# A change to a kernel

A Trainium2 kernel in Tile for eight cores. Each change is traced through the code before it is run; then its result is given, and at the end why.

## The inputs

From the reference program:

~~~python
kernel_name = 'mk_cond_resid_d2_seqx_r2_6880ef'
~~~

The reference program's inputs, by name, type and shape, before any split over the cores:

~~~text
x: bfloat16 [2, 2048, 512]
cond_1024: bfloat16 [2, 512]
L0_cond_W1: bfloat16 [512, 512]
L0_cond_b1: bfloat16 [512]
L0_cond_W2: bfloat16 [512, 512]
L0_cond_b2: bfloat16 [512]
L1_cond_W_z: bfloat16 [512, 512]
L1_cond_U_z: bfloat16 [512, 512]
L1_cond_C_z: bfloat16 [512, 512]
L1_cond_b_z: bfloat16 [512]
L1_cond_W_r: bfloat16 [512, 512]
L1_cond_U_r: bfloat16 [512, 512]
L1_cond_C_r: bfloat16 [512, 512]
L1_cond_b_r: bfloat16 [512]
L1_cond_W: bfloat16 [512, 512]
L1_cond_U: bfloat16 [512, 512]
L1_cond_C: bfloat16 [512, 512]
L1_cond_b: bfloat16 [512]
~~~

## The kernel

This version passes the check below.

~~~python
from concourse import mybir, bass
from concourse.libnrt import PhysicalAddress, get_dma_mask_from_physical, logical_to_physical_core_id
from concourse.masks import make_identity
AF = mybir.ActivationFunctionType
ALU = mybir.AluOpType
F32 = mybir.dt.float32
F16 = mybir.dt.float16
B16 = mybir.dt.bfloat16
GROUPS = [list(range(8))]
NSWEEP = 8
L = 4
def input_shard_spec():
    return {}
def _to_rank0(arm):
    rank = arm.logical % 8
    dst = logical_to_physical_core_id(arm.logical - rank, arm.node_id_4)
    mask = get_dma_mask_from_physical(arm.pa.phys, dst)
    return rank, PhysicalAddress.from_phys(dst, node_id=arm.node_id_4), mask
def kernel(tc, ins, outs):
    nc = tc.nc
    out = outs[0]
    pid = nc.partition_id()
    with tc.sbuf_pool(name="const", bufs=1) as cp, tc.sbuf_pool(name="work", bufs=3) as wp, tc.psum_pool(
        name="ps", bufs=1
    ) as pp:
        def bank(i, shape, dt=F32):
            return pp.tile(shape, dt, name=f"bank{i}", tag=f"b{i}")
        warm = cp.tile([128, 1], F32, name="warm")
        nc.vector.memset(warm[:], 0.0)
        nc.scalar.activation(warm[:], warm[:], AF.Sigmoid)
        ident = cp.tile([128, 128], B16, name="ident")
        make_identity(nc, ident[:])
        w1 = cp.tile([128, 4, 512], B16, name="w1")
        w2 = cp.tile([128, 4, 512], B16, name="w2")
        nc.sync.dma_start(out=w1[:], in_=ins["L0_cond_W1"].rearrange("(o p) i -> p o i", p=128))
        cond = cp.tile([2, 512], B16, name="cond")
        nc.scalar.dma_start(out=cond[:], in_=ins["cond_1024"][:, :])
        bias_names = ["L0_cond_b1", "L0_cond_b2", "L1_cond_b_r", "L1_cond_b", "L1_cond_b_z"]
        braw = cp.tile([20, 128], B16, name="braw")
        for i, n in enumerate(bias_names):
            nc.scalar.dma_start(out=braw[4 * i : 4 * i + 4, :], in_=ins[n].rearrange("(m p) -> m p", p=128))
        nc.sync.dma_start(out=w2[:], in_=ins["L0_cond_W2"].rearrange("(o p) i -> p o i", p=128))
        xs = cp.tile([128, 4, 512], B16, name="xs")
        idx = (pid % 2) * 4 + pid // 2
        xv = ins["x"].rearrange("b (q p j) f -> (b q) p (j f)", q=4, p=128)
        nc.sync.dma_start(out=xs[:].rearrange("p j f -> p (j f)"), in_=xv[bass.ds(idx, 1), :, :].rearrange("a p f -> (a p) f"))
        W, U, CC = {}, {}, {}
        suffix = {"r": "_r", "h": "", "z": "_z"}
        for g in ("z", "h", "r"):
            s = suffix[g]
            W[g] = cp.tile([128, 4, 512], B16, name=f"W{g}")
            CC[g] = cp.tile([128, 4, 512], B16, name=f"C{g}")
            U[g] = cp.tile([128, 4, 512], B16, name=f"U{g}")
            nc.sync.dma_start(out=CC[g][:], in_=ins[f"L1_cond_C{s}"].rearrange("(k p) m -> p k m", p=128))
            nc.sync.dma_start(out=W[g][:], in_=ins[f"L1_cond_W{s}"].rearrange("(k p) m -> p k m", p=128))
        for g in ("r", "z", "h"):
            nc.sync.dma_start(out=U[g][:], in_=ins[f"L1_cond_U{suffix[g]}"].rearrange("(k p) m -> p k m", p=128))
        ps = bank(6, [128, 512], B16)
        for k in range(4):
            nc.tensor.transpose(ps[:, 2 * k : 2 * k + 2], cond[:, k * 128 : (k + 1) * 128], ident[:2, :2])
        nc.tensor.transpose(ps[:, 8:28], braw[:], ident[:20, :20])
        cT = cp.tile([128, 4, 2], B16, name="cT")
        bT = cp.tile([128, 5, 4], F32, name="bT")
        nc.vector.tensor_copy(cT[:].rearrange("p a b -> p (a b)"), ps[:, 0:8])
        nc.vector.tensor_copy(bT[:].rearrange("p a b -> p (a b)"), ps[:, 8:28])
        def transposed(w, nm, bi):
            wt = cp.tile([128, 4, 512], B16, name=nm)
            for i in range(4):
                p_ = bank(bi[i % 2], [128, 512], B16)
                for o in range(4):
                    nc.tensor.transpose(p_[:, o * 128 : (o + 1) * 128], w[:, o, i * 128 : (i + 1) * 128], ident[:])
                if i % 2:
                    nc.vector.tensor_copy(wt[:, i, :], p_[:])
                else:
                    nc.scalar.copy(wt[:, i, :], p_[:])
            return wt
        def small_mm(wt, rhs, p_):
            for m in range(4):
                for k in range(4):
                    nc.tensor.matmul(p_[:, 2 * m : 2 * m + 2], wt[:, k, m * 128 : (m + 1) * 128], rhs[:, k, :], start=(k == 0), stop=(k == 3))
        def biased(p_, row, nm):
            o = cp.tile([128, 4, 2], F32, name=nm)
            nc.vector.tensor_tensor(o[:], p_[:].rearrange("p (m b) -> p m b", b=2), bT[:, row, :].unsqueeze(2).to_broadcast([128, 4, 2]), op=ALU.add)
            return o
        bsel = pid % 2
        with tc.high_priority():
            w1T = transposed(w1, "w1T", (0, 1))
            p_ = bank(7, [128, 8])
            small_mm(w1T, cT, p_)
            hpre = biased(p_, 0, "hpre")
            hsg = cp.tile([128, 4, 2], F32, name="hsg")
            nc.scalar.activation(hsg[:], hpre[:], AF.Sigmoid)
            h1 = cp.tile([128, 4, 2], B16, name="h1")
            nc.vector.tensor_mul(h1[:], hsg[:], hpre[:])
            w2T = transposed(w2, "w2T", (2, 3))
            p_ = bank(7, [128, 8])
            small_mm(w2T, h1, p_)
            gpre = biased(p_, 1, "gpre")
            gate2 = cp.tile([128, 4, 2], F32, name="gate2")
            nc.scalar.activation(gate2[:], gpre[:], AF.Sigmoid)
            nc.vector.tensor_scalar_add(gate2[:], gate2[:], 2.0)
            gme = cp.tile([128, 4], F32, name="gme")
            nc.vector.tensor_copy(gme[:].unsqueeze(2), gate2[:, :, bass.ds(bsel, 1)])
        x1f = cp.tile([128, 4, 4, 128], F32, name="x1f")
        x1b = cp.tile([128, 4, 512], B16, name="x1b")
        xps = []
        for m in range(4):
            p_ = bank((4, 5, 6, 0)[m], [128, 512], B16)
            xps.append(p_)
            for j in range(4):
                nc.tensor.transpose(p_[:, j * 128 : (j + 1) * 128], xs[:, j, m * 128 : (m + 1) * 128], ident[:])
            if m % 2:
                nc.vector.tensor_scalar(x1b[:, m, :], p_[:], gme[:, m : m + 1], None, op0=ALU.mult)
            else:
                nc.scalar.activation(x1b[:, m, :], p_[:], AF.Copy, scale=gme[:, m : m + 1])
        vme, P = {}, {}
        nb = 0
        for g in ("z", "h", "r"):
            p_ = bank(7, [128, 8])
            small_mm(CC[g], cT, p_)
            v2 = biased(p_, {"r": 2, "h": 3, "z": 4}[g], f"v2{g}")
            vme[g] = cp.tile([128, 4], F32, name=f"vme{g}")
            nc.vector.tensor_copy(vme[g][:].unsqueeze(2), v2[:, :, bass.ds(bsel, 1)])
            P[g] = cp.tile([128, 4, 2, 4, 64], B16, name=f"P{g}")
            for m in range(4):
                p_ = bank((1, 2, 3)[nb % 3], [128, 512])
                nb += 1
                for k in range(4):
                    nc.tensor.matmul(p_[:], W[g][:, k, m * 128 : (m + 1) * 128], x1b[:, k, :], start=(k == 0), stop=(k == 3))
                dst = P[g][:, :, :, m, :]
                src = p_[:].rearrange("p (j s c) -> p j s c", j=4, s=2)
                if m % 2:
                    nc.vector.tensor_scalar(dst, src, vme[g][:, m : m + 1], None, op0=ALU.add)
                else:
                    nc.scalar.activation(dst, src, AF.Identity, bias=vme[g][:, m : m + 1])
            if g == "z":
                for m in range(4):
                    nc.vector.tensor_scalar(x1f[:, :, m, :], xps[m][:].rearrange("p (j t) -> p j t", j=4), gme[:, m : m + 1], None, op0=ALU.mult)
        S = [[cp.tile([128, 4, 66], F16, name=f"S{s}{i}") for i in range(2)] for s in range(2)]
        Ax = [cp.tile([128, 4, 66], F16, name=f"Ax{s}") for s in range(2)]
        Bx = [cp.tile([128, 4, 66], F32, name=f"Bx{s}") for s in range(2)]
        for s in range(2):
            nc.gpsimd.memset(Ax[s][:], 0.0)
            nc.gpsimd.memset(Bx[s][:], 0.0)
        carr = [cp.tile([128, 10, 4], F16, name=f"carr{k}") for k in range(NSWEEP - 2)]
        csend = [cp.tile([128, 4], F16, name=f"csend{k}") for k in range(NSWEEP - 2)]
        for t in carr:
            nc.gpsimd.memset(t[:, 0:2, :], 0.0)
        every = cp.tile([128, 8, 4, 512], B16, name="every")
        nc.gpsimd.memset(every[:], 0.0)
        ycast = cp.tile([128, 4, 4, 128], B16, name="ycast")
        yt = cp.tile([128, 4, 512], B16, name="yt")
        NCAR = len(carr)
        def scan(s, nxt):
            if s == 1:
                nc.vector.tensor_copy(Bx[1][:, :, 0:1], S[0][nxt][:, :, 64:65])
            nc.vector.tensor_tensor_scan(
                S[s][nxt][:].rearrange("p m c -> p (m c)"),
                Ax[s][:].rearrange("p m c -> p (m c)"),
                Bx[s][:].rearrange("p m c -> p (m c)"),
                0.0,
                op0=ALU.mult,
                op1=ALU.add,
            )
        with tc.collective(
            replica_groups=GROUPS, shared_outs=[t[:, 2:10, :] for t in carr] + [every[:]], sems=NCAR + 4
        ) as cc:
            def send_carry(sw, nxt):
                if sw < NCAR:
                    nc.gpsimd.tensor_copy(csend[sw][:].unsqueeze(2), S[1][nxt][:, :, 64:65])
                    inc = cc.remote_dma_broadcast_einops(carr[sw][:, 2:10, :], csend[sw][:], remote_sem=cc.sems[sw], repeat="R p f -> S p R f")
                    cc.wait_inc(cc.sems[sw], inc, acquire=[carr[sw][:, 2:10, :]])
            for s in range(2):
                z = cp.tile([128, 4, 256], F16, name=f"iz{s}")
                zc = cp.tile([128, 4, 256], F16, name=f"izc{s}")
                hh = cp.tile([128, 4, 256], F16, name=f"ih{s}")
                zh = cp.tile([128, 4, 256], F16, name=f"izh{s}")
                nc.scalar.activation(z[:], P["z"][:, :, s].rearrange("p j m c -> p j (m c)"), AF.Sigmoid)
                nc.vector.tensor_scalar(zc[:], z[:], -1.0, 1.0, op0=ALU.mult, op1=ALU.add)
                nc.scalar.activation(hh[:], P["h"][:, :, s].rearrange("p j m c -> p j (m c)"), AF.Tanh)
                nc.vector.tensor_mul(zh[:], z[:], hh[:])
                a2 = cp.tile([128, 2, 256], F16, name=f"ia{s}")
                nc.gpsimd.tensor_mul(a2[:, 0], zc[:, 0], zc[:, 1])
                nc.gpsimd.tensor_mul(a2[:, 1], zc[:, 2], zc[:, 3])
                nc.gpsimd.tensor_mul(
                    Ax[s][:, :, 1:65],
                    a2[:, 0].rearrange("p (m c) -> p m c", m=4),
                    a2[:, 1].rearrange("p (m c) -> p m c", m=4),
                )
                prev = zh[:, 0]
                for j in range(1, 4):
                    t1 = wp.tile([128, 256], F16, name=f"it{s}")
                    nc.vector.tensor_mul(t1[:], zc[:, j], prev)
                    if j < 3:
                        t2 = wp.tile([128, 256], F16, name=f"iu{s}")
                        nc.vector.tensor_add(t2[:], t1[:], zh[:, j])
                        prev = t2[:]
                    else:
                        nc.vector.tensor_add(
                            Bx[s][:, :, 1:65],
                            t1[:].rearrange("p (m c) -> p m c", m=4),
                            zh[:, j].rearrange("p (m c) -> p m c", m=4),
                        )
                scan(s, 1)
            send_carry(0, 1)
            def mm(p_, g, rhs, with_p):
                if with_p is not None:
                    nc.tensor.matmul(p_[:].rearrange("p m c -> p (m c)"), ident[:], with_p.rearrange("p m c -> p (m c)"), start=True, stop=False)
                for m in range(4):
                    for k in range(4):
                        nc.tensor.matmul(
                            p_[:, m, :], U[g][:, k, m * 128 : (m + 1) * 128], rhs[:, k, :],
                            start=(with_p is None and k == 0), stop=(k == 3 and (m == 3 or with_p is None)),
                        )
            def wt(nm, dt=F16):
                return wp.tile([128, 4, 64], dt, name=nm)
            def emit_piece(j):
                p_ = bank(6 + j % 2, [128, 512], B16)
                for m in range(4):
                    nc.tensor.transpose(p_[:, m * 128 : (m + 1) * 128], ycast[:, j, m, :], ident[:])
                nc.scalar.copy(yt[:, j, :], p_[:])
            with tc.manual_schedule(engines={mybir.EngineType.PE}):
                for sw in range(1, NSWEEP):
                    last = sw == NSWEEP - 1
                    cur, nxt = sw % 2, (sw + 1) % 2
                    st = [S[s][cur][:, :, 0:64] for s in range(2)]
                    A = [None, None]
                    tl = [{}, {}]
                    for j in range(L):
                        def stage_r(s):
                            pr = bank(3 * s, [128, 4, 64])
                            mm(pr, "r", st[s], P["r"][:, j, s])
                            r = wt(f"r{s}")
                            nc.scalar.activation(r[:], pr[:], AF.Sigmoid)
                            rp = wt(f"rp{s}")
                            nc.vector.tensor_mul(rp[:], r[:], st[s])
                            tl[s]["rp"] = rp
                        def stage_z(s):
                            pz = bank(3 * s + 1, [128, 4, 64])
                            mm(pz, "z", st[s], None)
                            za = wt(f"za{s}", F32)
                            nc.vector.tensor_add(za[:], pz[:], P["z"][:, j, s])
                            zc, z = wt(f"zc{s}"), wt(f"z{s}")
                            nc.scalar.activation(zc[:], za[:], AF.Sigmoid, scale=-1.0)
                            nc.scalar.activation(z[:], za[:], AF.Sigmoid)
                            u = wt(f"u{s}")
                            nc.vector.tensor_mul(u[:], zc[:], st[s])
                            tl[s].update(z=z, zc=zc, u=u)
                            if last:
                                return
                            if j == 0:
                                A[s] = zc[:]
                            elif j < L - 1:
                                An = wt(f"A{s}")
                                nc.gpsimd.tensor_mul(An[:], A[s], zc[:])
                                A[s] = An[:]
                            else:
                                nc.gpsimd.tensor_mul(Ax[s][:, :, 1:65], A[s], zc[:])
                                t_ = wt(f"t{s}")
                                nc.gpsimd.tensor_mul(t_[:], Ax[s][:, :, 1:65], S[s][cur][:, :, 0:64])
                                ut = wt(f"ut{s}")
                                nc.gpsimd.tensor_sub(ut[:], u[:], t_[:])
                                tl[s]["ut"] = ut
                        def stage_h(s):
                            ph = bank(3 * s + 2, [128, 4, 64])
                            mm(ph, "h", tl[s]["rp"], P["h"][:, j, s])
                            hh = wt(f"hh{s}")
                            nc.scalar.activation(hh[:], ph[:], AF.Tanh)
                            zh = wt(f"zh{s}")
                            nc.vector.tensor_mul(zh[:], tl[s]["z"][:], hh[:])
                            if not last and j == L - 1:
                                nc.vector.tensor_add(Bx[s][:, :, 1:65], tl[s]["ut"][:], zh[:])
                                if s == 0:
                                    nc.gpsimd.tensor_copy(
                                        Bx[0][:, :, 0:1].rearrange("p m o -> p (m o)"),
                                        carr[sw - 1][:, bass.ds(pid, 1), :].rearrange("p o m -> p (o m)"),
                                    )
                                scan(s, nxt)
                                if s == 1:
                                    send_carry(sw, nxt)
                                return
                            pn = wt(f"pn{s}")
                            nc.vector.tensor_add(pn[:], tl[s]["u"][:], zh[:])
                            st[s] = pn[:]
                            if last:
                                sl = slice(s * 64, (s + 1) * 64)
                                nc.vector.tensor_add(ycast[:, j, :, sl], x1f[:, j, :, sl], pn[:])
                        stage_r(0)
                        stage_z(0)
                        stage_r(1)
                        if last and j > 0:
                            emit_piece(j - 1)
                        stage_h(0)
                        stage_z(1)
                        stage_h(1)
                emit_piece(3)
            order = [(j, r) for j in range(4) for r in range(8)]
            for arm in tc.SwitchCoreId([mybir.EngineType.Pool], n=128):
                rank, pa, mask = _to_rank0(arm)
                if rank == 0:
                    cc.wait_entry_barrier(synchronizes=[every[:]])
                    for j in range(4):
                        total = 0
                        for src in range(1, 8):
                            phys = logical_to_physical_core_id(arm.logical + src, arm.node_id_4)
                            total += bin(get_dma_mask_from_physical(phys, arm.pa.phys)).count("1")
                        cc.wait_inc(cc.sems[NCAR + j], total, acquire=[every[:, 1:8, j, :]])
                else:
                    for j in range(4):
                        cc.remote_dma(
                            every[:, rank, j, :], yt[:, j, :], remote_sem=cc.sems[NCAR + j],
                            pid=pa.pnc, routing_id=pa.rid, dma_engine_mask=mask,
                        )
        ov = out.rearrange("b (q p j) f -> b q p j f", q=4, p=128)
        for j in range(4):
            nc.sync.dma_start(out=ov[0, 0, :, j, :], in_=yt[:, j, :])
            ev = every[:, :, j, :].rearrange("p (q b) f -> p q b f", b=2)
            nc.sync.dma_start(out=ov[0, 1:4, :, j, :].rearrange("q p f -> p q f"), in_=ev[:, 1:4, 0, :])
            nc.scalar.dma_start(out=ov[1, :, :, j, :].rearrange("q p f -> p q f"), in_=ev[:, :, 1, :])
~~~

## The check

Each version is built for the chip and then run in the instruction-level simulator with its race detector on. The run must end, and the outputs must be finite and agree with the reference within bounds. A version can fail by a data race, a semaphore race, a deadlock, NaN or inf, wrong values, a read of memory that it has not written, or a refusal by the build. The simulator fills memory that was never written with NaN and refuses most reads of bytes that still belong to an earlier tile. Tile gives a tile its slot at its first write; tiles of one tag take their slots in the order in which the code first writes them, while other ready work may be reordered; a deadlock over slots is found when the kernel is built. The race detector takes semaphore waits and drains, with what follows from them, as order. Queue order serves between TensorE's matmuls and transposes, except in the row-tile case below; on another engine it does not order a compute instruction's write after an earlier compute instruction's read, whatever the distance. It also counts as data races, when nothing orders them, two engines on one PSUM bank and 32-partition quadrant, reads included; two matmuls from different row tiles of one tiling mode into one bank and quadrant; and two Pool instructions in which different Q7 cores both read or both write the same 16 partitions, the cores being counted from each operand's start partition. A wait on an engine's compute instruction covers its earlier compute instructions. Most reads of SBUF or PSUM bytes last written under another tensor's name are refused, padding included.

## Change 1, to the kernel above

~~~diff
--- before.py
+++ after.py
@@ -136,7 +136,11 @@
             if g == "z":
                 for m in range(4):
                     nc.vector.tensor_scalar(x1f[:, :, m, :], xps[m][:].rearrange("p (j t) -> p j t", j=4), gme[:, m : m + 1], None, op0=ALU.mult)
-        S = [[cp.tile([128, 4, 66], F16, name=f"S{s}{i}") for i in range(2)] for s in range(2)]
+        S = [[cp.tile([128, 266], F16, name=f"S{s}{i}") for i in range(2)] for s in range(2)]
+        def starts(s, i):
+            return S[s][i][:, 0:264].rearrange("p (m c) -> p m c", m=4)[:, :, 2:66]
+        def ends(s, i):
+            return S[s][i][:, 2:266].rearrange("p (m c) -> p m c", m=4)[:, :, 64:65]
         Ax = [cp.tile([128, 4, 66], F16, name=f"Ax{s}") for s in range(2)]
         Bx = [cp.tile([128, 4, 66], F32, name=f"Bx{s}") for s in range(2)]
         for s in range(2):
@@ -153,9 +157,9 @@
         NCAR = len(carr)
         def scan(s, nxt):
             if s == 1:
-                nc.vector.tensor_copy(Bx[1][:, :, 0:1], S[0][nxt][:, :, 64:65])
+                nc.vector.tensor_copy(Bx[1][:, :, 1:2], ends(0, nxt))
             nc.vector.tensor_tensor_scan(
-                S[s][nxt][:].rearrange("p m c -> p (m c)"),
+                S[s][nxt][:, 1:265],
                 Ax[s][:].rearrange("p m c -> p (m c)"),
                 Bx[s][:].rearrange("p m c -> p (m c)"),
                 0.0,
@@ -167,7 +171,7 @@
         ) as cc:
             def send_carry(sw, nxt):
                 if sw < NCAR:
-                    nc.gpsimd.tensor_copy(csend[sw][:].unsqueeze(2), S[1][nxt][:, :, 64:65])
+                    nc.gpsimd.tensor_copy(csend[sw][:].unsqueeze(2), ends(1, nxt))
                     inc = cc.remote_dma_broadcast_einops(carr[sw][:, 2:10, :], csend[sw][:], remote_sem=cc.sems[sw], repeat="R p f -> S p R f")
                     cc.wait_inc(cc.sems[sw], inc, acquire=[carr[sw][:, 2:10, :]])
             for s in range(2):
@@ -183,7 +187,7 @@
                 nc.gpsimd.tensor_mul(a2[:, 0], zc[:, 0], zc[:, 1])
                 nc.gpsimd.tensor_mul(a2[:, 1], zc[:, 2], zc[:, 3])
                 nc.gpsimd.tensor_mul(
-                    Ax[s][:, :, 1:65],
+                    Ax[s][:, :, 2:66],
                     a2[:, 0].rearrange("p (m c) -> p m c", m=4),
                     a2[:, 1].rearrange("p (m c) -> p m c", m=4),
                 )
@@ -197,7 +201,7 @@
                         prev = t2[:]
                     else:
                         nc.vector.tensor_add(
-                            Bx[s][:, :, 1:65],
+                            Bx[s][:, :, 2:66],
                             t1[:].rearrange("p (m c) -> p m c", m=4),
                             zh[:, j].rearrange("p (m c) -> p m c", m=4),
                         )
@@ -219,82 +223,146 @@
                 for m in range(4):
                     nc.tensor.transpose(p_[:, m * 128 : (m + 1) * 128], ycast[:, j, m, :], ident[:])
                 nc.scalar.copy(yt[:, j, :], p_[:])
-            with tc.manual_schedule(engines={mybir.EngineType.PE}):
-                for sw in range(1, NSWEEP):
-                    last = sw == NSWEEP - 1
-                    cur, nxt = sw % 2, (sw + 1) % 2
-                    st = [S[s][cur][:, :, 0:64] for s in range(2)]
-                    A = [None, None]
-                    tl = [{}, {}]
-                    for j in range(L):
-                        def stage_r(s):
-                            pr = bank(3 * s, [128, 4, 64])
-                            mm(pr, "r", st[s], P["r"][:, j, s])
-                            r = wt(f"r{s}")
-                            nc.scalar.activation(r[:], pr[:], AF.Sigmoid)
-                            rp = wt(f"rp{s}")
-                            nc.vector.tensor_mul(rp[:], r[:], st[s])
-                            tl[s]["rp"] = rp
-                        def stage_z(s):
-                            pz = bank(3 * s + 1, [128, 4, 64])
-                            mm(pz, "z", st[s], None)
-                            za = wt(f"za{s}", F32)
-                            nc.vector.tensor_add(za[:], pz[:], P["z"][:, j, s])
-                            zc, z = wt(f"zc{s}"), wt(f"z{s}")
-                            nc.scalar.activation(zc[:], za[:], AF.Sigmoid, scale=-1.0)
-                            nc.scalar.activation(z[:], za[:], AF.Sigmoid)
-                            u = wt(f"u{s}")
-                            nc.vector.tensor_mul(u[:], zc[:], st[s])
-                            tl[s].update(z=z, zc=zc, u=u)
+            HALF = ((0, 2), (2, 4))
+            T = 3.9
+            offs = ((0.0, 0.69, 1.94), (1.25, 2.63, 3.19))
+            ops = []
+            def at(t, fn, *args):
+                ops.append((t, len(ops), fn, args))
+            st = [starts(s, 1) for s in range(2)]
+            A = [None, None]
+            tl = [{}, {}]
+            def halves(s, g):
+                return [bank(2 * s + h, [128, 2, 64]) for h in range(2)]
+            def mm_half(s, g, rhs, j):
+                ps_ = halves(s, g)
+                for h, (lo, hi) in enumerate(HALF):
+                    nc.tensor.matmul(ps_[h][:].rearrange("p m c -> p (m c)"), ident[:], P[g][:, j, s, lo:hi].rearrange("p m c -> p (m c)"), start=True, stop=False)
+                for k0, k1 in HALF:
+                    for h, (lo, hi) in enumerate(HALF):
+                        for m in range(lo, hi):
+                            for k in range(k0, k1):
+                                nc.tensor.matmul(ps_[h][:, m - lo, :], U[g][:, k, m * 128 : (m + 1) * 128], rhs[:, k, :], start=False, stop=(k == 3 and m == hi - 1))
+                return ps_
+            def pe_r(s, j):
+                tl[s]["pr"] = mm_half(s, "r", st[s], j)
+                tl[s]["r"], tl[s]["rp"] = wt(f"r{s}"), wt(f"rp{s}")
+            def act_r(s, h):
+                lo, hi = HALF[h]
+                nc.scalar.activation(tl[s]["r"][:, lo:hi], tl[s]["pr"][h][:], AF.Sigmoid)
+            def dve_r(s, h):
+                lo, hi = HALF[h]
+                nc.vector.tensor_mul(tl[s]["rp"][:, lo:hi], tl[s]["r"][:, lo:hi], st[s][:, lo:hi])
+            def pe_z(s, j):
+                pz = tl[s]["pz"] = bank(4 + s, [128, 4, 64])
+                mm(pz, "z", st[s], None)
+                tl[s].update(za=wt(f"za{s}", F32), z=wt(f"z{s}"), zc=wt(f"zc{s}"), u=wt(f"u{s}"))
+            def dve_za(s, j):
+                nc.vector.tensor_add(tl[s]["za"][:], tl[s]["pz"][:], P["z"][:, j, s])
+            def act_z(s):
+                nc.scalar.activation(tl[s]["z"][:], tl[s]["za"][:], AF.Sigmoid)
+            def act_zc(s):
+                nc.scalar.activation(tl[s]["zc"][:], tl[s]["za"][:], AF.Sigmoid, scale=-1.0)
+            def dve_u(s):
+                nc.vector.tensor_mul(tl[s]["u"][:], tl[s]["zc"][:], st[s])
+            def pool_a(s, j):
+                zc = tl[s]["zc"]
+                if j == 0:
+                    A[s] = zc[:]
+                else:
+                    An = wt(f"A{s}")
+                    nc.gpsimd.tensor_mul(An[:], A[s], zc[:])
+                    A[s] = An[:]
+            def pool_ap(s, cur):
+                tl[s]["ap"] = wt(f"ap{s}")
+                nc.gpsimd.tensor_mul(tl[s]["ap"][:], A[s], starts(s, cur))
+            def pool_w(s):
+                tl[s]["w"] = wt(f"w{s}")
+                nc.gpsimd.tensor_sub(tl[s]["w"][:], st[s], tl[s]["ap"][:])
+            def dve_ut(s):
+                nc.vector.tensor_mul(tl[s]["u"][:], tl[s]["zc"][:], tl[s]["w"][:])
+            def dve_ax(s):
+                nc.vector.tensor_mul(Ax[s][:, :, 2:66], A[s], tl[s]["zc"][:])
+            def pe_h(s, j):
+                tl[s]["ph"] = mm_half(s, "h", tl[s]["rp"], j)
+                tl[s].update(hh=wt(f"hh{s}"), zh=wt(f"zh{s}"), pn=wt(f"pn{s}"))
+            def act_h(s, h):
+                lo, hi = HALF[h]
+                nc.scalar.activation(tl[s]["hh"][:, lo:hi], tl[s]["ph"][h][:], AF.Tanh)
+            def dve_zh(s, h):
+                lo, hi = HALF[h]
+                nc.vector.tensor_mul(tl[s]["zh"][:, lo:hi], tl[s]["z"][:, lo:hi], tl[s]["hh"][:, lo:hi])
+            def dve_pn(s, h):
+                lo, hi = HALF[h]
+                nc.vector.tensor_add(tl[s]["pn"][:, lo:hi], tl[s]["u"][:, lo:hi], tl[s]["zh"][:, lo:hi])
+                if h == 1:
+                    st[s] = tl[s]["pn"][:]
+            def dve_y(s, j):
+                sl = slice(s * 64, (s + 1) * 64)
+                nc.vector.tensor_add(ycast[:, j, :, sl], x1f[:, j, :, sl], st[s])
+            def pool_carry(sw):
+                nc.gpsimd.tensor_copy(
+                    Bx[0][:, :, 1:2].rearrange("p m o -> p (m o)"),
+                    carr[sw - 1][:, bass.ds(pid, 1), :].rearrange("p o m -> p (o m)"),
+                )
+            def dve_b(s, h):
+                lo, hi = HALF[h]
+                nc.vector.tensor_add(Bx[s][:, lo:hi, 2:66], tl[s]["u"][:, lo:hi], tl[s]["zh"][:, lo:hi])
+            def dve_scan(s, h, nxt):
+                lo, hi = HALF[h]
+                if s == 1:
+                    nc.vector.tensor_copy(Bx[1][:, lo:hi, 1:2], ends(0, nxt)[:, lo:hi])
+                f = lambda t: t[:, lo:hi].rearrange("p m c -> p (m c)")
+                nc.vector.tensor_tensor_scan(S[s][nxt][:, 1 + lo * 66 : 1 + hi * 66], f(Ax[s]), f(Bx[s]), 0.0, op0=ALU.mult, op1=ALU.add)
+                if h == 1:
+                    st[s] = starts(s, nxt)
+            for sw in range(1, NSWEEP):
+                last = sw == NSWEEP - 1
+                cur, nxt = sw % 2, (sw + 1) % 2
+                for j in range(L):
+                    base = ((sw - 1) * L + j) * T
+                    for s in range(2):
+                        tr, tz, th = (base + o for o in offs[s])
+                        at(tr, pe_r, s, j)
+                        at(tz, pe_z, s, j)
+                        at(th, pe_h, s, j)
+                        for h in range(2):
+                            at(tr + 0.74 + 0.16 * h, act_r, s, h)
+                            at(tr + 1.04 + 0.16 * h, dve_r, s, h)
+                            at(th + 0.74 + 0.16 * h, act_h, s, h)
+                            at(th + 1.04 + 0.16 * h, dve_zh, s, h)
+                        at(tz + 0.75, dve_za, s, j)
+                        at(tz + 1.22, act_z, s)
+                        at(tz + 1.53, act_zc, s)
+                        if last or j < L - 1:
+                            at(tz + 1.97, dve_u, s)
+                        else:
+                            at(tr + 0.01, pool_w, s)
+                            at(tz + 1.97, dve_ut, s)
+                            at(tz + 1.98, dve_ax, s)
+                        if not last and j < L - 1:
+                            at(tz + 1.98, pool_a, s, j)
+                            if j == L - 2:
+                                at(tz + 1.99, pool_ap, s, cur)
+                        if last or j < L - 1:
+                            for h in range(2):
+                                at(th + 1.31 + 0.16 * h, dve_pn, s, h)
                             if last:
-                                return
-                            if j == 0:
-                                A[s] = zc[:]
-                            elif j < L - 1:
-                                An = wt(f"A{s}")
-                                nc.gpsimd.tensor_mul(An[:], A[s], zc[:])
-                                A[s] = An[:]
-                            else:
-                                nc.gpsimd.tensor_mul(Ax[s][:, :, 1:65], A[s], zc[:])
-                                t_ = wt(f"t{s}")
-                                nc.gpsimd.tensor_mul(t_[:], Ax[s][:, :, 1:65], S[s][cur][:, :, 0:64])
-                                ut = wt(f"ut{s}")
-                                nc.gpsimd.tensor_sub(ut[:], u[:], t_[:])
-                                tl[s]["ut"] = ut
-                        def stage_h(s):
-                            ph = bank(3 * s + 2, [128, 4, 64])
-                            mm(ph, "h", tl[s]["rp"], P["h"][:, j, s])
-                            hh = wt(f"hh{s}")
-                            nc.scalar.activation(hh[:], ph[:], AF.Tanh)
-                            zh = wt(f"zh{s}")
-                            nc.vector.tensor_mul(zh[:], tl[s]["z"][:], hh[:])
-                            if not last and j == L - 1:
-                                nc.vector.tensor_add(Bx[s][:, :, 1:65], tl[s]["ut"][:], zh[:])
-                                if s == 0:
-                                    nc.gpsimd.tensor_copy(
-                                        Bx[0][:, :, 0:1].rearrange("p m o -> p (m o)"),
-                                        carr[sw - 1][:, bass.ds(pid, 1), :].rearrange("p o m -> p (o m)"),
-                                    )
-                                scan(s, nxt)
-                                if s == 1:
-                                    send_carry(sw, nxt)
-                                return
-                            pn = wt(f"pn{s}")
-                            nc.vector.tensor_add(pn[:], tl[s]["u"][:], zh[:])
-                            st[s] = pn[:]
-                            if last:
-                                sl = slice(s * 64, (s + 1) * 64)
-                                nc.vector.tensor_add(ycast[:, j, :, sl], x1f[:, j, :, sl], pn[:])
-                        stage_r(0)
-                        stage_z(0)
-                        stage_r(1)
-                        if last and j > 0:
-                            emit_piece(j - 1)
-                        stage_h(0)
-                        stage_z(1)
-                        stage_h(1)
-                emit_piece(3)
-            order = [(j, r) for j in range(4) for r in range(8)]
+                                at(th + 1.7, dve_y, s, j)
+                        else:
+                            if s == 0:
+                                at(th, pool_carry, sw)
+                            for h in range(2):
+                                at(th + 1.31 + 0.2 * h, dve_b, s, h)
+                                at(th + 1.52 + 0.2 * h, dve_scan, s, h, nxt)
+                            if s == 1:
+                                at(th + 1.9, send_carry, sw, nxt)
+                    if last:
+                        at(base + T + 1.24, emit_piece, j)
+            E_ = mybir.EngineType
+            with tc.manual_schedule(engines={E_.PE, E_.Activation, E_.DVE}):
+                for _, _, fn, args in sorted(ops, key=lambda o: o[:2]):
+                    fn(*args)
             for arm in tc.SwitchCoreId([mybir.EngineType.Pool], n=128):
                 rank, pa, mask = _to_rank0(arm)
                 if rank == 0:
@@ -312,8 +380,9 @@
                             pid=pa.pnc, routing_id=pa.rid, dma_engine_mask=mask,
                         )
         ov = out.rearrange("b (q p j) f -> b q p j f", q=4, p=128)
-        for j in range(4):
-            nc.sync.dma_start(out=ov[0, 0, :, j, :], in_=yt[:, j, :])
-            ev = every[:, :, j, :].rearrange("p (q b) f -> p q b f", b=2)
-            nc.sync.dma_start(out=ov[0, 1:4, :, j, :].rearrange("q p f -> p q f"), in_=ev[:, 1:4, 0, :])
-            nc.scalar.dma_start(out=ov[1, :, :, j, :].rearrange("q p f -> p q f"), in_=ev[:, :, 1, :])
+        with tc.manual_schedule(engines={mybir.EngineType.SP}):
+            for j in range(4):
+                nc.sync.dma_start(out=ov[0, 0, :, j, :], in_=yt[:, j, :])
+                ev = every[:, :, j, :].rearrange("p (q b) f -> p q b f", b=2)
+                nc.sync.dma_start(out=ov[0, 1:4, :, j, :].rearrange("q p f -> p q f"), in_=ev[:, 1:4, 0, :])
+                nc.sync.dma_start(out=ov[1, :, :, j, :].rearrange("q p f -> p q f"), in_=ev[:, :, 1, :])
~~~

### Trace

1. Hunks in order. (a) `S` becomes `[128, 266]` F16, with views `starts` and `ends`. (b) `scan` writes `S[s][nxt][:, 1:265]`, and the seed column of `Bx[1]` moves from 0 to 1. (c) `send_carry` reads `ends(1, nxt)`. (d, e) The map columns of `Ax` and `Bx` move from 1:65 to 2:66. (f) The sweep loop becomes a list `ops` of (time, serial, function), sorted and then emitted. The r and h gates are split into halves over banks 2s and 2s+1, z uses bank 4+s, and pieces use banks 6 and 7. The manual order covers PE, Activation and DVE. New wp tags are `ap{s}` and `w{s}`. (g) The output DMAs all go on SP, in manual order.

2. Does the shifted layout agree with itself? Scan element m*66+c lands at S position 1+m*66+c. The seed is at c=1, so the start state of chunk 0 is at m*66+2. `starts` takes columns 2:66 of a view based at 0, hence m*66+2 to m*66+65, the same positions. The end state is at c=65, position m*66+66. `ends` is based at 2 and takes column 64, giving m*66+66. For m=3 that is 264, the last position that `1:265` writes. Positions 0 and 265 are never written and never read. The layout holds.

3. Do the zeros still reset each m? `Ax` columns 0 and 1 are written only by the memset, since all later writes go to 2:66. `Bx` column 0 stays zero and column 1 is the seed, zero for s=0 in sweep 0. The scan therefore passes 0, then the seed, then 64 maps. The half scan covers `1 + lo*66 : 1 + hi*66`: 1:133 and 133:265. Each starts from 0.0, which the zero column makes harmless.

4. Is accumulation in the half banks right? In `mm_half` each bank gets one identity matmul with `start=True` over all 128 columns, then only `start=False`. The Trainium skill (PSUM) says `first_mm` clears bits over the whole bank and quadrants; here it is the first write of each bank's group, and the two halves have separate banks. For z, `mm(..., None)` has `start` at k=0 for each m, after the previous m has finished its four k, so no open group loses its bits. This closes.

5. Bank reuse under the ordered queues, s=0, j=0: `pe_r` at 0.00, `act_r` at 0.74 and 0.90, `pe_h` at 1.94, `act_h` at 2.68 and 2.84, the next `pe_r` at 3.90. Every reader of banks 0 and 1 is emitted before the next writer. For s=1: 1.25, readers 1.99 and 2.15, `pe_h` 3.19, readers 3.93 and 4.09, next 5.15. The z banks: `pe_z(1)` 2.63, `dve_za` 3.38, next 6.53. No slot cycle arises from these.

6. The sorted list now decides program order, so each producer must precede its consumer there. For s=0 with offsets 0.00, 0.69, 1.94:
   - `dve_r` 1.04 and 1.20, before `pe_h` 1.94;
   - `dve_za` 1.44, `act_z` 1.91, `act_zc` 2.22, `dve_u` 2.66;
   - `dve_zh` 2.98 and 3.14, `dve_pn` 3.25 and 3.41, then the next `pe_r` 3.90.
   Every read follows its write.

7. The same for s=1, offsets 1.25, 2.63, 3.19:
   - `dve_r` 2.29 and 2.45, before `pe_h` 3.19;
   - `dve_za` 3.38, `act_z` 3.85, `act_zc` 4.16;
   - `dve_zh` at 3.19+1.04 = 4.23 and 4.39, after `act_z`;
   - `dve_pn` at `th + 1.31 + 0.16 * h`: 4.50 and 4.66;
   - `dve_u` at `tz + 1.97`: 2.63+1.97 = 4.60.
   So `dve_pn(1, 0)` is emitted at 4.50, before `dve_u(1)` at 4.60. Is the tile it reads written elsewhere first?

8. `pe_z` makes it: `tl[s].update(za=..., u=wt(f"u{s}"))`, a fresh tile at 2.63 in every trip. Its only writers are `dve_u` and, at j=3, `dve_ut`, both at `tz + 1.97`. `dve_pn` does `tensor_add(pn[:, lo:hi], tl[s]["u"][:, lo:hi], tl[s]["zh"][:, lo:hi])`. At 4.50 `tl[1]["u"]` is already the new tile of this trip, and nothing has written it. A dependency tracked from the code order cannot run backwards from a later write; that later write becomes a write after a read instead. DVE is also in the manual order, so the add stays ahead of the multiplication. The margin of 0.10 is far above any rounding of the float sums, and `base` is common to both.

9. Trips. sw=1, j=0: base 0, read at 4.50, write at 4.60, no earlier tile of tag `u1` in existence. A middle trip, sw=3, j=1: base 9*3.9 = 35.1, read at 39.60, write at 39.70. At sw=1, j=3: base 11.7, `dve_b(1, 0)` at 11.7+4.50 = 16.20 and `dve_ut(1)` at 16.30, the same inversion. In sw=7 `dve_pn` and `dve_u` repeat it. Only h=0 of s=1 is affected; h=1 at 4.66 follows the write.

10. What does the first such read meet? It is the first access to a tile that gets its slot only at its first write, in the very first trip of the new loop. The bytes under that name are unwritten: NaN fill, or another tile's bytes. That is a read of memory not written, met at the first such add if the build gets that far. Whether the builder turns it into its own error first is not decided by the printed lines.

11. Remaining places. `pool_w` for s=0, j=3 at 3.91 after the trip base minus 3.9: it reads `ap` from j=2 (emitted at 2.68 of that trip) and `st` after `dve_pn` at 3.41. For s=1, `pool_ap` is at 4.62 and `pool_w` at 5.16. `dve_ax` at 4.61 precedes the half scan at 4.71. Algebraically u = zc*(st − A*start) gives zc*st − Ax*start, the old `ut`. `pool_carry` at `th` precedes the scan at `th + 1.52`. `send_carry` at 5.09 follows the scan's second half at 4.91. `emit_piece` at 5.14 follows `dve_y` of s=1 at 4.89. All of these close.

12. The output DMAs move from Activation's queue to SP. They read the same `yt` and `every` slices into disjoint parts of `out`, so the change is only in the issuer. No fault there.

13. Weighing: the layout, PSUM groups, bank order and carry path hold. One inversion is certain on every schedule: `dve_pn(1, 0)` before `dve_u(1)`, because DVE is held to the emitted order. The forecast is failure by a read of a tile never written, first at sw=1, j=0, s=1, h=0. A builder refusal or a deadlock over the tile's slot is the less likely face of the same fault.

Verdict before the run: it reads memory that it has not written, or goes out of bounds (chance of passing: 4 in 100).

### Result

The version read memory that it had not written, or went out of bounds.

~~~text
concourse.bass_interp.WorkerFailure: Worker process crashed during simulation: 1 (exit code 1), 2 (exit code 1), 3 (exit code 1), 4 (exit code 1), 5 (exit code 1), 6 (exit code 1), 7 (exit code 1), 8 (exit code 1)
Worker 1 raised RuntimeError: Attempt to read data for sbuf tensor u1_635 (id: 100) accessed memory that's uninitialized
(The other workers' errors are in this exception's `raised`, and on stderr.)
~~~

## Trying a fix

Steps 7 to 9 already found it: `u1_635` is a tile of tag `u1`, made by `pe_z(1)`. `dve_pn(1, 0)` is emitted at 4.50, before its writer `dve_u(1)` at 4.60; `dve_b` and `dve_ut` repeat it. Worker 1 reports that uninitialized read. Both writers need a time below 4.50.

~~~diff
--- before.py
+++ after.py
@@ -336,8 +336,8 @@
                         at(tz + 1.53, act_zc, s)
                         if last or j < L - 1:
-                            at(tz + 1.97, dve_u, s)
+                            at(tz + 1.8, dve_u, s)
                         else:
                             at(tr + 0.01, pool_w, s)
-                            at(tz + 1.97, dve_ut, s)
+                            at(tz + 1.8, dve_ut, s)
                             at(tz + 1.98, dve_ax, s)
                         if not last and j < L - 1:
~~~

For s=1 the write moves to 4.43, after `act_zc` at 4.16 and before the reads at 4.50; for s=0 it moves to 2.49, after 2.22. `st[1]` still changes only at 4.66, and `pool_w` at `tr + 0.01` stays ahead of `dve_ut`. No tile or space is added. The remaining risk is a race, a slot cycle or an fp16 deviation in the rewritten loop that the first read hid; the recount shows none. Chance of passing: 85 in 100.

The patched version passed the check.

The passing run confirms that the early read was the fault and that 4.43 cures it; no chip ran the patched version. It adds no wait beyond the producer's own and gives up no part of the change. The cause's "Both writers need a time below 4.50" is too strong: putting `dve_pn` and `dve_b` of s=1 after 4.60, with the scan and `st` readers kept behind them, is another place to mend. "`st[1]` still changes only at 4.66" holds where `dve_pn` runs; at j=3 of sweeps 1 to 6 it changes at 4.91, with the second half scan, and the moved `dve_ut` reads `w` in place of `st[1]`.

## Why change 1 failed

The deciding rule is that Tile takes dependencies from the code as emitted, so a read emitted ahead of its tile's first write has no producer to wait for. The check refuses such a read of unwritten bytes. Before the change `stage_z` stood ahead of `stage_h` in every trip, which put the write of `u` first.

A chip would be harmed (not run): the Trainium skill (PSUM) calls VectorE's queue strict FIFO, so the add would take whatever bytes the slot held.

The trace in hindsight. The forecast was right, by the real cause; steps 7 and 8 decided it. The times in step 9 recount correctly, as does "Only h=0 of s=1 is affected".

Step 12 misstates the move: "The output DMAs move from Activation's queue to SP". Of the three per j, only the `ov[1, ...]` one moved, since the other two were already `nc.sync.dma_start`. Its "the change is only in the issuer" also leaves out that `manual_schedule(engines={mybir.EngineType.SP})` now holds SP to the code's order, which step 1 had noted.

Step 10 left open whether the builder would refuse first; the first result shows that the build got through and the simulator objected. The patched version passed, so no second fault stood behind this one under the check.

To carry over. When a kernel's emission order comes from sorting hand-set times, with the engines held to it, compute each producer's and consumer's time for every stream and half, since offsets that work for one stream can invert in another.
